# A change to a kernel

A Trainium2 kernel in raw Bass. Each change is traced through the code before it is run; then its result is given, and at the end why.

## The inputs

From the reference program:

~~~python
kernel_name = 'mk_adj_preln_d2_adj_r2_905e27'
~~~

The reference program's inputs, by name, type and shape:

~~~text
x: float32 [3327, 256]
adj: float32 [3327, 3327]
L0_gnn_W: float32 [256, 256]
L0_gnn_b: float32 [256]
L1_gnn_W1: float32 [256, 64]
L1_gnn_W2: float32 [64, 64]
L1_gnn_W3: float32 [256, 64]
L1_gnn_U1: float32 [2, 256, 256]
L1_gnn_U2: float32 [2, 256, 256]
L1_gnn_U3: float32 [2, 256, 256]
L1_gnn_gamma: float32 [256]
L1_gnn_beta: float32 [256]
~~~

## The kernel

This version passes the check below. Parts that the changes do not touch are left out, as marked.

~~~python
import math
import concourse.bass as bass
from concourse.bass import OrderedEngineSet
from concourse import mybir
from contextlib import ExitStack
FP32 = mybir.dt.float32
BF16 = mybir.dt.bfloat16
FP16 = mybir.dt.float16
I32 = mybir.dt.int32
ALU = mybir.AluOpType
ACT = mybir.ActivationFunctionType
AX = mybir.AxisListType
P = 128
N = 3327
# ... lines 15 to 17 left out
NT = (N + P - 1) // P
NP = NT * P
TAIL = N - (NT - 1) * P
# ... lines 21 to 24 left out
BITS = float(1 << 23)
FIRST_T = (0.67657238, 1.78427799)
FIRST_MEAN = (-0.63995741, -0.94682075)
TOP_BITS = 15
TOP = float(1 << TOP_BITS)
FIRST = tuple(c + TOP_BITS * (1.0 - f) for c, f in zip((24.513, -121.681), FIRST_T))
MEAN_LEAST = -30.0
EVALS_SCALAR = (2, 2)
# ... lines 33 to 36 left out
GUARD = 0.25
SETTLED = 33.0
CEILING = 1.0001 * TOP
# ... lines 40 to 59 left out
LOGIT_CHUNKS = [(c, min(CHUNK, HALF_N - c)) for c in range(0, HALF_N, CHUNK)]
NL = len(LOGIT_CHUNKS)
LOGITS_EARLY = list(range(min(2, NL)))
LOGITS_LATE = list(range(min(2, NL), NL))
# ... lines 64 to 67 left out
TEAMS = [(k, min(TEAM, NT - k)) for k in range(0, NT, TEAM)]
NTEAM = len(TEAMS)
# ... lines 70 to 73 left out
def graph_layers(nc, x, adj, w0, b0, w1, w2, w3, u1, u2, u3, gamma, beta, out):
    ctx = ExitStack()
    with ctx:
        def sb(name, shape, dt=FP32):
            return ctx.enter_context(nc.sbuf_tensor(name, shape, dt))
        def sem(name):
            return ctx.enter_context(nc.semaphore(name))
# ... lines 81 to 92 left out
        expo_all = sb("expo", [P, 2, NP])
        expo = [expo_all[:, b, :] for b in range(2)]
        natural = [expo[b][:, 0:NP // 2].bitcast(BF16) for b in range(2)]
# ... lines 96 to 100 left out
        terms = scraps[:, 0:N]
# ... lines 102 to 106 left out
        unread = sieve[:, 0:N // 4 + 1].bitcast(mybir.dt.uint8)[:, 0:N]
# ... lines 108 to 118 left out
        unused = [terms, turned[:, :].bitcast(mybir.dt.uint8)[:, 0:N]]
# ... lines 120 to 136 left out
        x1_homes = [(home.rearrange("p (t d) -> p t d", t=n), n) for home, n in (
            (expo[0][:, 0:13 * D], 13), (k_all[:, 1, 0:6 * D], 6), (k_all[:, 0, 2 * D:6 * D], 4), (late_home[:, 0:3 * D], 3))]
# ... lines 139 to 144 left out
        rstd = sb("rstd", [P, NT])
        row_n = sb("row_n", [P, NT])
        col_n = sb("col_n", [P, NT])
        deg_inv = sb("deg_inv", [P, NT])
        row_inv = sb("row_inv", [P, NT])
        col_inv = sb("col_inv", [P, NT])
        maxes = sb("maxes", [P, NL])
        below_max_all = sb("below_max", [P, 2, 2])
        neg_max = [below_max_all[:, b, 0:1] for b in range(2)]
        neg_least = [below_max_all[:, b, 1:2] for b in range(2)]
# ... lines 155 to 161 stand in the diff
        kept_inv_all = sb("kept_inv", [P, 2])
        kept_inv = [kept_inv_all[:, b:b + 1] for b in range(2)]
        found = sb("found", [P, 2, 8])
        tried = [[found[:, b, 2 * r:2 * r + 1] for r in range(2)] for b in range(2)]
        minus_under = [[found[:, b, 2 * r + 1:2 * r + 2] for r in range(2)] for b in range(2)]
        total = [found[:, b, 4:5] for b in range(2)]
        target = [found[:, b, 5:6] for b in range(2)]
        slack = [found[:, b, 6:7] for b in range(2)]
        last_cut = [found[:, b, 7:8] for b in range(2)]
        acts = sb("acts", [P, 8])
        cells = sb("cells", [P, 8])
        first = acts[:, 0:1]
        bias = acts[:, 1:2]
        signs = acts[:, 2:3]
        lack = acts[:, 3:4]
        neg_count = acts[:, 4:5]
# ... lines 178 to 189 left out
        point = points[0]
        cuts = [mine[:, 7:8], mine[:, 0:1]]
        my_total = mine[:, 4:5]
        my_target = mine[:, 5:6]
        my_slack = mine[:, 6:7]
        goal = mine[:, 3:4]
        bracket = mine[:, 8:12]
        goal_by_side = mine[:, 12:16]
        ends_t = sb("ends_t", [P, 4])
        ends_c = sb("ends_c", [P, 4])
# ... lines 200 to 206 stand in the diff
        k_other = cells[:, 2:3]
        spare = stats[:, :, :].rearrange("p t e -> p (t e)")
        rest = sb("rest", [P, BEST])
        sorted_e = sb("sorted_e", [P, MOST])
        prefix = sb("prefix", [P, MOST + 1])
        mass = prefix[:, 0:1]
        row_powers = sb("row_powers", [P, 2])
        power = row_powers[:, 0:1]
        below = row_powers[:, 1:2]
        ranks = sb("ranks", [P, 8])
        lists = [sieve[:, HALF - 3 * MOST:HALF], scraps[:, N - N % 4 - 12 * MOST:N - N % 4].bitcast(FP32)]
# ... lines 218 to 234 left out
        again = odd4[0:1, 5:6].bitcast(I32)
        odd_n = sb("odd_n", [1, 1], I32)
# ... lines 237 to 243 left out
        x_in = [sem(f"x_in_{g}") for g in range(NTEAM)]
# ... lines 245 to 267 left out
        low_second = sem("low_second")
# ... lines 269 to 284 left out
        keys_out = sem("keys_out")
        team_stored = [sem(f"team_stored_{b}") for b in range(2)]
        queries_out = sem("queries_out")
        nat_in = [sem(f"nat_in_{n}") for n in range(2)]
        s_stored = [sem(f"s_stored_{n}") for n in range(4)]
        adj_flipped = sem("adj_flipped")
        adj_moved_v = sem("adj_moved_v")
        adj_moved_s = sem("adj_moved_s")
        conv_out = sem("conv_out")
        proj_out = sem("proj_out")
        first_turned = sem("first_turned")
# ... lines 296 to 301 stand in the diff
        hi_made = sem("hi_made")
        lo_made = sem("lo_made")
        hi_turned = sem("hi_turned")
        lo_turned = sem("lo_turned")
        pv_done = [sem(f"pv_done_{n}") for n in range(2)]
        x_turned = [sem(f"x_turned_{n}") for n in range(2)]
        x_t_ready = [sem(f"x_t_ready_{n}") for n in range(2)]
        qk_step = sem("qk_step")
        u_in = [sem(f"u_in_{n}") for n in range(2)]
        s_in = [[sem(f"s_in_{n}_{b}") for b in range(2)] for n in range(2)]
# ... lines 312 to 352 left out
        V, A, G, T = nc.vector, nc.scalar, nc.gpsimd, nc.tensor
# ... lines 354 to 379 left out
        def convolve_all(eng, convolve):
            convolve(at(0, 0), at(0, 1), first=True)
            with eng.Fori(0, NT // 4) as i:
                for j in range(1, 5):
                    convolve(at(i, j), at(i, j + 1))
        def is_last(t):
            return isinstance(t, int) and t == NT - 1
        def tile3(buf, t):
            return buf[:, t, :] if isinstance(t, int) else buf[:, bass.ds(t, 1), :].rearrange("p a d -> p (a d)")
        def tile4(buf, t, part):
# ... lines 390 to 395 stand in the diff
            return ap.rearrange("p a b -> p (a b)")
        block = ctx.enter_context(nc.Block())
        @block.sync
        def _(sp):
            def spread(v):
                return v.rearrange("(a n) -> a n", a=1).broadcast_to([P, D])
            for g, (t0, n) in enumerate(TEAMS):
                full = min(n, NT - 1 - t0)
                sp.dma_start(xcur[:, t0:t0 + full, :], x[t0 * P:(t0 + full) * P, :].rearrange("(t p) d -> p t d", p=P)).then_inc(
                    x_in[g], DMA)
            sp.wait_ge(x_pad, 1)
            sp.dma_start(xcur[0:TAIL, NT - 1, :], x[(NT - 1) * P:N, :]).then_inc(x_in[NTEAM - 1], DMA)
# ... lines 408 to 416 left out
            def store_s(tile):
                t, _, _, _, q = tile
                sp.wait_ge(s_made, t + 1)
                sp.dma_start(dram_tile(s_dram, t), flat(s_buf[q][:, :, :])).then_inc(s_stored[q], DMA)
            with sp.Fori(0, NT // 4) as i:
                for j in range(4):
                    store_s(at(i, j))
            for j in range(NT % 4):
                store_s(at(NT // 4, j))
            def load_q(s, m, b):
# ... lines 427 to 433 stand in the diff
                        load_q(0, 0, b)
                sp.wait_ge(queries_out, g + 1)
                for h, k0, k1 in by_half(t0, n):
                    sp.dma_start(q_dram[0, k0:k1].rearrange("t d p -> d t p"),
                                 q_team[g % 2][DA * (1 - h):DA * (2 - h), (k0 - t0) * P:(k1 - t0) * P].rearrange(
                                     "d (t p) -> d t p", p=P)).then_inc(team_stored[g % 2], DMA)
            for q in range(4):
                sp.wait_ge(s_stored[q], DMA * ((NT + 3 - q) // 4 + 1))
            for b in range(2):
                sp.wait_ge(team_stored[b], DMA * stores_of(NTEAM + (NTEAM + b) % 2))
            for b in range(2):
                sp.dma_start(flat(s_tile[b][:, :, :]), s_dram[tile_of(0, b)]).then_inc(s_in[0][b], DMA)
            for t in range(2, 4):
                sp.wait_ge(logits_ready[0], (t - 1) * NL)
# ... lines 448 to 455 left out
            for t in range(NT):
# ... lines 457 to 460 left out
                if t + 4 < NT:
                    sp.wait_ge(logits_ready[0], (t + 3) * NL)
# ... lines 463 to 469 left out
                if t == NT - 2:
                    sp.wait_ge(logits_ready[0], NT * NL)
# ... lines 472 to 488 left out
            def load_first_result():
                sp.wait_ge(logits_ready[1], NT * NL)
# ... lines 491 to 496 left out
            def load(t, m, b):
                if is_last(t):
                    load_first_result()
                if not (isinstance(t, int) and t >= NT - 2):
                    sp.wait_ge(logits_ready[1], (t + 1) * NL)
# ... lines 502 to 504 left out
                if not is_last(t):
# ... lines 506 to 513 left out
            sp.dma_start(out[(NT - 1) * P:N, :], y_all[0:TAIL, NT - 1, :]).then_inc(out_done, DMA)
            sp.wait_ge(out_done, DMA * 3)
        @block.gpsimd
        def _(pool):
# ... lines 518 to 526 left out
            G.memset(ceiling[:, :], CEILING)
            G.memset(count_cap[:, :], float(PICKS[0]))
# ... lines 529 to 533 left out
            for slot, (of_t, of_one, way) in enumerate(((0.0, 0.0, -1.0), (0.9, 0.0, 1.0), (0.0, CEILING, 1.0), (-0.1035, 0.0, -1.0))):
# ... lines 535 to 539 left out
            for b in range(2):
                G.memset(natural[b][:, N:NP], 0.0)
            G.memset(window[:, N:NP], 0.0)
# ... lines 543 to 545 left out
            def load_adj(t, m, b):
                pool.wait_ge(adj_flipped, (t - 1) * NA + 8)
                pool.wait_ge(col_added, t + 1)
                if is_last(t):
                    G.memset(natural[b][:, :], 0.0)
                    pool.drain()
                    pool.dma_start(natural[b][0:TAIL, 0:N], adj[(NT - 1) * P:N, :]).then_inc(nat_in[b], DMA)
                else:
                    pool.dma_start(natural[b][:, 0:N], adj[bass.ds(t * P, P), :]).then_inc(nat_in[b], DMA)
            pool.wait_ge(x_in[NTEAM - 2], DMA)
# ... lines 556 to 567 left out
            for g, (t0, n) in enumerate(TEAMS):
# ... lines 569 to 571 left out
                last.then_inc(low_second, 1)
            pool.wait_ge(x1_stored, DMA * NTEAM)
# ... lines 574 to 577 left out
                for c in range(NP // LO_CHUNK):
                    cols = slice(c * LO_CHUNK, (c + 1) * LO_CHUNK)
                    if c > 0:
                        pool.drain()
                    if c % 2 == 0:
                        pool.wait_ge(hi_made, t * 2 + c // 2 + 1)
                    last = G.tensor_tensor(natural_lo[:, cols], window[:, cols], natural_hi[:, cols], ALU.subtract)
                last.then_inc(lo_made, 1)
            def add_x(t, m, b):
                pool.wait_ge(y_out[0], t + 2)
# ... lines 588 to 598 stand in the diff
                    diffused_low(t, m, b)
                if not (isinstance(t, int) and t >= NT - 2):
                    few(t + 2, b)
                if not (isinstance(t, int) and t == 0):
                    add_x(t - 1, m - 1 + b, 1 - b)
            for b in range(2):
                few(b, b)
            diffused_low(0, 0, 0)
            skewed_loop(pool, low_parts)
            add_x(NT - 1, NT // 2 - 1, 1)
# ... lines 609 to 612 left out
            def first_bracket(t, m, b):
# ... lines 614 to 619 left out
                G.tensor_scalar(span[:, :], found[:, b, 0:4:2], AIM[1] + GUARD, None, ALU.mult)
# ... lines 621 to 664 left out
        def _(act):
# ... lines 666 to 670 left out
            for g, (t0, n) in enumerate(TEAMS):
                if g + 1 < NTEAM:
                    deviation_x(g + 1)
                act.wait_ge(norm_x, g + 1)
                for t in range(t0, t0 + n):
                    A.activation(x1_all[:, t, :], xcur[:, t, :], ACT.Relu, scale=rstd[:, t:t + 1], bias=mean[:, t:t + 1])
                act.drain()
                A.activation(parts[:, t0:t0 + n, 0:D], x1_all[:, t0:t0 + n, :], ACT.Copy).then_inc(high_first, 1)
            def move_flipped(tile, g):
# ... lines 680 to 684 left out
                A.activation(flat(s_buf[q][:, k0:k0 + n, :]), flip_ps[1][:, :].bitcast(BF16)[:, 0:n * P], ACT.Copy).then_inc(adj_moved_s, 1)
            def turned_out(t):
                act.wait_ge(conv_turned, t + 1)
                A.activation(flat(xt[:, :, :]), pv_ps[:, 0:D], ACT.Copy).then_inc(conv_turned_out, 1)
            def multiplied_weights():
                act.wait_ge(w1_flipped, 1)
                A.activation(w1_turned, pv_ps[0:DA, 0:D], ACT.Copy).then_inc(w1_moved, 1)
                act.wait_ge(w12_done, 1)
                for slot in (0, 2):
                    last = A.activation(wqk[:, :, slot, :], lg[1][:, CHUNK:CHUNK + DC * DA].rearrange("p (c a) -> p c a", c=DC), ACT.Copy)
                last.then_inc(w12_out, 1)
            def convolve(tile, after, first=False):
                t, _, b, _, _ = tile
                if not first:
# ... lines 699 to 703 left out
                A.activation(y_tile[:, :], conv_ps[b][:, 0:D], ACT.Copy)
                A.activation(row_n[:, bass.ds(t, 1)], conv_ps[b][:, D:D + 1], ACT.Copy).then_inc(conv_out, 1)
                if first:
# ... lines 707 to 713 left out
            def query_key(t, m, b):
                k_rows, q_rows = slice(DA * b, DA * (b + 1)), slice(DA * (1 - b), DA * (2 - b))
                act.wait_ge(qk_step, t + 1)
                A.activation(k_all[k_rows, 1, bass.ds(m * P, P)], flip_ps[1][k_rows, 0:P], ACT.Copy)
                act.wait_ge(q_stored[1], DMA * (t + 1))
                A.activation(q_stage[q_rows, :], flip_ps[1][q_rows, 0:P], ACT.Copy).then_inc(qk_out, 1)
# ... lines 720 to 727 left out
            def queries(g):
                t0, n = TEAMS[g]
                act.wait_ge(projected, g + 1)
                if len(by_half(t0, n)) > 1:
                    act.wait_ge(keys_out, g + 1)
                if g >= 2:
                    act.wait_ge(team_stored[g % 2], DMA * stores_of(g))
                for h, k0, k1 in by_half(t0, n):
                    rows, cols = slice(DA * (1 - h), DA * (2 - h)), slice((k0 - t0) * P, (k1 - t0) * P)
                    last = A.activation(q_team[g % 2][rows, cols], flip_ps[g % 2][rows, cols], ACT.Copy)
                last.then_inc(queries_out, 1)
            def turned_x(g):
                n = TEAMS[g][1]
                act.wait_ge(first_turned, g + 1)
                A.activation(turned_team[g % 2][:, 0:n * D], lg[g % 2][:, 0:n * D], ACT.Copy).then_inc(first_x, 1)
            deviation(0)
            for g, (t0, n) in enumerate(TEAMS):
                if g + 1 < NTEAM:
                    deviation(g + 1)
                act.wait_ge(norm_ready, g + 1)
                for t in range(t0, t0 + n):
                    A.activation(xcur[:, t, :], x1_all[:, t, :], ACT.Relu, scale=rstd[:, t:t + 1], bias=mean[:, t:t + 1]).then_inc(
# ... lines 750 to 753 left out
                A.activation(parts[:, t0:t0 + n, 0:D], xcur[:, t0:t0 + n, :], ACT.Copy).then_inc(high_second, 1)
                if g >= 2:
                    queries(g - 2)
            turned_x(NTEAM - 1)
            queries(NTEAM - 2)
            queries(NTEAM - 1)
            act.wait_ge(x1_stored, DMA * NTEAM)
            for s in range(2):
                act.drain()
                r0, r1 = DA * s, DA * (s + 1)
                def exponentials(t, b):
                    act.wait_ge(logits_copied[s], t + 1)
                    A.activation(expo[b][:, 0:N], expo[b][:, 0:N], ACT.Exp, bias=neg_max[b],
                                 accum_out=total[b])
                    A.activation(centre[:, :], expo[b][:, N:N + 1], ACT.Relu, bias=neg_least[b])
                    act.drain()
                    A.activation(first[:, :], total[b].bitcast(I32), ACT.Copy, scale=FIRST_T[s], bias=(FIRST[s] + FIRST_MEAN[s] * MEAN_LEAST) * BITS)
# ... lines 771 to 790 stand in the diff
                    last = A.activation(minus_under[b][r], neg_count[:, :], ACT.Identity, scale=tried[b][r], bias=lack[:, :])
                    if s == 1 and r == 1:
                        last.then_inc(expo_ready[1], 1)
                        return
                    act.drain()
                    power, by, after = (POWER, last_bias, last_cut[b]) if r == 1 else (SCALAR_POWER[s], bias, tried[b][1])
                    A.activation(step_by[:, :], minus_under[b][r].bitcast(I32), ACT.Identity, scale=-power, bias=by[:, :])
                    act.drain()
# ... lines 799 to 804 stand in the diff
                    act.wait_ge(fb_turned[s], t + 1)
                    if s == 0:
                        act.wait_ge(lo_ready[0], t + 1)
                    A.activation(xfb[:, 0:D], s_ps[:, 0:D], ACT.Copy, scale=row_inv[:, bass.ds(tile_of(m, b), 1)])
                    last = A.activation(xfb[:, D:2 * D], s_ps[:, 0:D] if s == 0 else s_ps[:, D:2 * D], ACT.Copy,
                                        scale=col_inv[:, bass.ds(tile_of(m, b), 1)])
                    if s == 0:
                        act.drain()
                        last = A.activation(tile4(both, tile_of(m, b), 0), xfb[:, :], ACT.Copy)
                    last.then_inc(fb_ready[s], 1)
                def high_part(t):
                    act.wait_ge(probs_ready[0], t + 1)
                    act.wait_ge(hi_turned, t * DMA + DMA)
                    for h in range(2):
                        cols = slice(h * HALF, (h + 1) * HALF)
                        A.activation(natural_hi[:, cols], window[:, cols], ACT.Copy).then_inc(hi_made, 1)
                def attended(t, m, b):
                    act.wait_ge(pv_done[0], t + 1)
                    act.wait_ge(xa_stored[0][b], DMA * (m + 1))
                    A.activation(ht[b][:, :], kept_ps[0][:, 0:D], ACT.Copy, scale=kept_inv[b]).then_inc(xa_ready[0], 1)
# ... lines 825 to 827 left out
                def turned_out(t):
                    act.wait_ge(x_turned[0], t + 1)
                    A.activation(flat(xfbt[:, :, :]), flip_ps[1][:, :], ACT.Copy)
                    A.activation(flat(xt[:, :, :]), pv_ps[:, D:2 * D], ACT.Copy).then_inc(x_t_ready[0], 1)
                def result_out(t):
                    act.wait_ge(y_done[0], t + 2)
                    act.wait_ge(y_stored[0], t * DMA + DMA)
                    A.activation(y_tile[:, :], pv_ps[:, 0:D], ACT.Copy).then_inc(y_out[0], 1)
                def first_step(t, m, b):
                    more = not (isinstance(t, int) and t >= NT - 2)
                    before = None if isinstance(t, int) and t == 0 else (t - 1, m - 1 + b, 1 - b)
# ... lines 839 to 846 left out
                    if more:
                        refine(b, 0)
# ... lines 849 to 855 left out
                    if more:
                        refine(b, 1)
# ... lines 858 to 867 left out
                def step(t, m, b):
                    more = not (isinstance(t, int) and t >= NT - 2)
                    for g, (k0, n) in enumerate(P_GROUPS):
                        act.wait_ge(p_flipped, t * NG + g + 2)
                        A.activation(probs_t[:, k0 * P:(k0 + n) * P], flip_ps[g % 2][:, 0:n * P], ACT.Copy).then_inc(p_moved, 1)
                    if is_last(t):
                        act.wait_ge(var_ready, 1)
                        A.activation(rstd[:, 0:NT - 1], rstd[:, 0:NT - 1], ACT.Sqrt).then_inc(std_ready, 1)
                    if more:
                        exponentials(t + 2, b)
                        refine(b, 0)
                    act.wait_ge(pv_done[1], t + 1)
                    A.activation(ht[b][:, :], pv_ps[:, 0:D], ACT.Copy, scale=kept_inv[b]).then_inc(xa_ready[1], 1)
                    if more:
                        refine(b, 1)
# ... lines 883 to 885 left out
                    A.activation(flat(xfbt[:, :, :]), flip_ps[1][:, :], ACT.Copy)
                    A.activation(flat(xt[:, :, :]), pv_ps[:, D:2 * D], ACT.Copy).then_inc(x_t_ready[1], 1)
                    if not is_last(t):
                        diffused(t + 1, m + b, 1 - b)
                    act.wait_ge(y_done[1], t + 2)
                    y, column = tile3(y_all, tile_of(m, b)), bass.ds(tile_of(m, b), 1)
                    A.activation(y, pv_ps[:, 0:D], ACT.Copy, accum_out=y_sum[:, :]).then_inc(y_out[1], 1)
                    act.drain()
                    A.activation(mean[:, column], y_sum[:, :], ACT.Copy, scale=-1.0 / D)
                    act.drain()
                    A.activation(turned[:, 0:D], y, ACT.Square, bias=mean[:, column], accum_out=var[:, column]).then_inc(y_moments, 1)
# ... lines 897 to 903 stand in the diff
                    first_end(NT - 1, NT // 2 - 1, 1)
                else:
                    tiles_loop(act, step)
            act.wait_ge(var_ready, 2)
            A.activation(rstd[:, NT - 1:NT], rstd[:, NT - 1:NT], ACT.Sqrt).then_inc(std_ready, 1)
        @block.tensor
        def _(pe):
            pe.wait_ge(consts_ready, 1)
            pe.wait_ge(weights_in, DMA * 5)
            def turn_convolved(t):
# ... lines 914 to 947 left out
            def convolve(tile, after, first=False):
# ... lines 949 to 951 left out
                for k in range(NT):
                    if first and k in TEAM_STARTS:
                        pe.wait_ge(low_first, TEAM_STARTS.index(k) + 1)
                    if not first and k == TURN_AT:
                        turn_convolved(t - 1)
                    if not first and k == PROJECT_AT:
# ... lines 958 to 964 left out
                if first:
# ... lines 966 to 989 left out
            for g, (t0, n) in enumerate(TEAMS):
                if g + 1 < NTEAM:
                    turn_x(g + 1)
                pe.wait_ge(first_x, g + 1)
                if g >= 2:
                    pe.wait_ge(keys_out, g - 1)
                    pe.wait_ge(queries_out, g - 1)
                for h, k0, k1 in by_half(t0, n):
                    for c in range(DC):
                        last = T.matmul(flip_ps[g % 2][:, (k0 - t0) * P:(k1 - t0) * P], flat(wqk[:, c, 1 - h:3 - h, :]),
# ... lines 1000 to 1007 stand in the diff
                    pe.wait_ge(q_in[1][0], DMA * 2)
                    pe.wait_ge(qk_out, NT - 1)
                    for c in chunks:
                        c0, w = LOGIT_CHUNKS[c]
                        pe.wait_ge(logits_used[0], NT * NL + 2)
                        pe.wait_ge(logits_used[1], c + 1)
                        for h in range(2):
                            last = T.matmul(lg[c % 2][:, h * CHUNK:h * CHUNK + w], q_tile[0][DA * h:DA * (h + 1), :],
                                            k_all[DA * h:DA * (h + 1), 1, c0:c0 + w], start=True, stop=True)
                        last.then_inc(logits_ready[1], 1)
                def logits(t, b, uses, chunks):
                    pe.wait_ge(q_in[s][b], DMA * 2 * uses)
                    for c in chunks:
                        c0, w = LOGIT_CHUNKS[c]
                        pe.wait_ge(logits_used[s], t * NL + c + 1)
                        for h in range(2):
                            last = T.matmul(lg[c % 2][:, h * CHUNK:h * CHUNK + w], q_tile[b][DA * h:DA * (h + 1), :],
                                            k_all[DA * h:DA * (h + 1), s, c0:c0 + w], start=True, stop=True)
                        last.then_inc(logits_ready[s], 1)
# ... lines 1027 to 1045 left out
                def attend(t):
                    pe.wait_ge(xa_ready[0], t + 2)
                    for p, (turned_p, ready) in enumerate(((turned_hi, hi_turned), (turned_lo, lo_turned))):
                        if is_last(t):
# ... lines 1050 to 1067 left out
                def first_step(t, m, b):
                    def left(n):
                        return not isinstance(t, int) or t + n < NT
                    attend(t)
                    if left(3):
                        logits(t + 3, 1 - b, m + 2 + b, LOGITS_LATE)
# ... lines 1074 to 1080 left out
                    if left(4):
                        logits(t + 4, b, m + 3, LOGITS_EARLY)
# ... lines 1083 to 1085 left out
                def step(t, m, b):
                    more = not (isinstance(t, int) and t >= NT - 2)
                    if more:
                        logits(t + 2, b, m + 2, LOGITS_EARLY)
                    pe.wait_ge(probs_ready[1], t + 1)
                    for g, (k0, n) in enumerate(P_GROUPS):
# ... lines 1092 to 1097 left out
                        if more and g in LATE_AFTER:
                            logits(t + 2, b, m + 2, [LOGITS_LATE[LATE_AFTER.index(g)]])
# ... lines 1100 to 1104 left out
                            last = T.matmul(kept_ps[1][:, 0:D], probs_t[:, k * P:(k + 1) * P], xcur[:, k, :], start=(k == 0),
                                            stop=(k == NT - 1))
                    last.then_inc(pv_done[1], 1)
                    pe.wait_ge(fb_ready[1], t + 2)
                    turn_diffused()
                    if is_last(t):
                        turn_kept(t, b)
                    else:
                        diffuse(t + 1, 1 - b, m + 1 + b, kept=(t, b))
                    pe.wait_ge(x_t_ready[1], t + 1)
# ... lines 1115 to 1124 stand in the diff
                    pe.wait_ge(xa_in, DMA)
                pe.wait_ge(u_in[s], DMA * 3)
                if s == 0:
                    logits(2, 0, 2, LOGITS_EARLY + LOGITS_LATE)
                    logits(3, 1, 2, LOGITS_EARLY)
                    with pe.Fori(0, NT // 2 - 2) as i:
                        for b in range(2):
                            first_step(i * 2 + b, i, b)
                    for t in range(NT - 4, NT):
                        first_step(t, t // 2, t % 2)
# ... lines 1135 to 1138 left out
        def _(dve):
# ... lines 1140 to 1160 left out
            def input_moments(g):
                dve.wait_ge(x_in[g], DMA * (2 if g == NTEAM - 1 else 1))
# ... lines 1163 to 1172 left out
            for g in range(NTEAM):
                if g + 1 < NTEAM:
# ... lines 1175 to 1199 left out
            def convolve(tile, after, first=False):
                if not first:
# ... lines 1202 to 1243 left out
            def keys(g):
                t0, n = TEAMS[g]
                dve.wait_ge(projected, g + 1)
                for h, k0, k1 in by_half(t0, n):
                    rows = slice(DA * h, DA * (h + 1))
                    last = V.tensor_scalar(k_all[rows, 0, (k0 - HALF_T * h) * P:(k1 - HALF_T * h) * P],
                                           flip_ps[g % 2][rows, (k0 - t0) * P:(k1 - t0) * P], 1.0, None, ALU.mult, ALU.add,
                                           accum_out=rest[rows, g:g + 1])
                last.then_inc(keys_out, 1)
            V.memset(rest[:, 0:NTEAM], 0.0)
            dve.drain()
            result_moments(0)
            for g in range(NTEAM):
# ... lines 1257 to 1261 left out
                if g + 1 < NTEAM:
# ... lines 1263 to 1266 left out
            keys(NTEAM - 2)
            keys(NTEAM - 1)
            dve.drain()
            def exps(b, c0, c1):
                if isinstance(b, int):
                    return expo_all[:, b, c0:c1]
                return expo_all[:, bass.ds(b, 1), c0:c1].rearrange("p a n -> p (a n)")
            def exps_of_halves(b, c0, c1):
                halves = expo_all[:, :, :].rearrange("p a (h n) -> p a h n", h=2)
                if isinstance(b, int):
                    return halves[:, b, :, c0:c1]
                return halves[:, bass.ds(b, 1), :, c0:c1].rearrange("p a h n -> p (a h) n")
            def below_max(b):
                if isinstance(b, int):
                    return below_max_all[:, b, :]
                return below_max_all[:, bass.ds(b, 1), :].rearrange("p a n -> p (a n)")
            def of_two(buf, b):
                return buf[:, b:b + 1] if isinstance(b, int) else buf[:, bass.ds(b, 1)]
            def found_of(b, c0, c1):
                if isinstance(b, int):
                    return found[:, b, c0:c1]
                return found[:, bass.ds(b, 1), c0:c1].rearrange("p a n -> p (a n)")
            def lead_of(b):
                if isinstance(b, int):
                    return lead[:, b, :]
                return lead[:, bass.ds(b, 1), :].rearrange("p a n -> p (a n)")
            for s in range(2):
                def copy_logits(t, b, chunks):
                    for c in chunks:
                        c0, w = LOGIT_CHUNKS[c]
                        dve.wait_ge(logits_ready[s], t * NL + c + 1)
                        V.tensor_scalar(exps_of_halves(b, c0, c0 + w),
                                             lg[c % 2][:, :].rearrange("p (h n) -> p h n", h=2)[:, :, 0:w], 1.0, None, ALU.mult, ALU.max,
                                             accum_out=maxes[:, c:c + 1]).then_inc(logits_used[s], 1)
                    if NL - 1 not in chunks:
                        return
                    dve.drain()
                    V.tensor_reduce(out=top[:, :], in_=maxes[:, :], axis=AX.X, op=ALU.max)
                    dve.drain()
                    V.tensor_tensor(below_max(b), offsets[:, :], top.broadcast_to([P, 2]), ALU.subtract).then_inc(
                        logits_copied[s], 1)
                picks = PICKS[s]
                cut = cuts[s]
                dump = (unread, terms)[s]
                def mass_under(b, out):
                    V.scalar_tensor_tensor(out=out, in0=exps(b, 0, N), scalar=cut, in1=exps(b, 0, N),
                                           op0=ALU.is_lt, op1=ALU.mult, accum_out=under[:, :])
# ... lines 1314 to 1318 left out
                def evaluate(b):
# ... lines 1320 to 1330 left out
                    V.reciprocal(weight[:, :], reach[:, 1:2])
                    V.tensor_tensor(reach[:, 0:1], reach[:, 0:1], bracket[:, 3:4], ALU.mult)
                    V.scalar_tensor_tensor(out=settled[:, :], in0=bracket[:, 0:1], scalar=SETTLED, in1=under[:, :],
                                           op0=ALU.mult, op1=ALU.is_ge)
                    dve.drain()
                    V.scalar_tensor_tensor(out=cut, in0=weight[:, :], scalar=reach[:, 0:1], in1=bracket[:, 0:1],
# ... lines 1337 to 1340 left out
                def find_odd(flags, t):
                    if is_last(t):
# ... lines 1343 to 1355 left out
                def keep_flags(b):
                    V.tensor_tensor_scan(csum[:, 1:9], top8[:, :], top8[:, :], mass, ALU.add, ALU.max)
                    dve.drain()
                    V.tensor_scalar(keep8[:, :], csum[:, 0:8], my_target, None, ALU.is_lt)
                    dve.drain()
                def take_picked(b, t):
# ... lines 1362 to 1371 left out
                    V.tensor_tensor(below[:, :], mass, my_target, ALU.is_lt)
# ... lines 1373 to 1375 left out
                way = -(-N // ways) if s == 1 else -(-HALF // (ways // 2))
# ... lines 1377 to 1380 left out
                def rank(b):
                    if s == 0:
                        for h, (c0, c1) in enumerate(((0, HALF), (HALF, N))):
                            V.scalar_tensor_tensor(out=sieve[:, 0:c1 - c0], in0=exps(b, c0, c1), scalar=cut, in1=exps(b, c0, c1),
                                                   op0=ALU.is_lt, op1=ALU.mult, accum_out=sieved[:, h:h + 1])
# ... lines 1386 to 1394 left out
                    else:
                        mass_under(b, window[:, 0:N])
# ... lines 1397 to 1399 left out
                        for w in range(ways):
                            V.max(out=best[:, w * 8:(w + 1) * 8], in_=window[:, w * way:min((w + 1) * way, N)])
# ... lines 1402 to 1413 left out
                    V.tensor_scalar(past, prefix[:, 0:picks], my_target, None, ALU.is_ge)
                    V.scalar_tensor_tensor(out=taken, in0=prefix[:, 0:picks], scalar=my_target, in1=sorted_e[:, 0:picks],
                                           op0=ALU.is_lt, op1=ALU.mult, accum_out=taken_sum[:, :])
                    dve.drain()
                    V.tensor_tensor_reduce(out=junk, in0=past, in1=sorted_e[:, 0:picks], scale=1.0, scalar=0.0,
                                           op0=ALU.mult, op1=ALU.max, accum_out=below[:, :])
# ... lines 1420 to 1422 left out
                    V.tensor_scalar(junk, taken, below[:, :], 0.0, ALU.is_equal, ALU.add, accum_out=tied[:, :])
                    V.tensor_scalar(rest[:, 0:ways], eighths, below[:, :], 0.0,
                                    ALU.is_gt, ALU.add, accum_out=crowded[:, :])
                    dve.drain()
                def flag(ties):
# ... lines 1428 to 1430 left out
                    V.tensor_scalar(equal, ranks[:, :], tied, below[:, :], ALU.is_lt, ALU.mult)
# ... lines 1432 to 1434 left out
                def take_ties(b):
                    if isinstance(b, int):
                        V.match_replace(out=window[:, 0:N], in_to_replace=equal, in_values=exps(b, 0, N), imm_value=TAKE)
                    else:
                        with dve.If(b < 1):
                            V.match_replace(out=window[:, 0:N], in_to_replace=equal, in_values=exps(0, 0, N), imm_value=TAKE)
                        with dve.Else():
                            V.match_replace(out=window[:, 0:N], in_to_replace=equal, in_values=exps(1, 0, N), imm_value=TAKE)
# ... lines 1443 to 1449 left out
                def move_cut(b):
                    V.tensor_scalar(cut, cut, CEILING, None, ALU.min)
                    dve.drain()
                    V.tensor_scalar(weight[:, :], cut, MARGIN, my_slack, ALU.mult, ALU.add)
# ... lines 1454 to 1461 left out
                    V.tensor_scalar(reach[:, 1:2], weight[:, :], under[:, :], cut, ALU.mult, ALU.mult)
                    dve.drain()
                    V.tensor_scalar(reach[:, 1:2], reach[:, 1:2], CEILING, None, ALU.min)
# ... lines 1465 to 1468 left out
                def climb(b):
                    for grow in CLIMB:
                        mass_under(b, dump)
                        dve.drain()
                        V.tensor_scalar(weight[:, :], under[:, :], my_slack, grow - 1.0, ALU.is_le, ALU.mult)
                        dve.drain()
                        V.scalar_tensor_tensor(out=cut, in0=weight[:, :], scalar=cut, in1=cut, op0=ALU.mult,
                                               op1=ALU.add)
                        dve.drain()
                    mass_under(b, dump)
                    dve.drain()
                    V.tensor_scalar(settled[:, :], under[:, :], my_slack, None, ALU.is_le)
                    dve.drain()
                    V.copy_predicated(cut, settled[:, :], ceiling[:, :])
# ... lines 1483 to 1504 stand in the diff
                        take_ties(b)
                    else:
                        dve.wait_ge(lo_turned, t * DMA + DMA)
                        take_above(b, False, 0, N // 2)
                    sum_kept()
                    dve.wait_ge(flags_in[s], DMA * (t + 1))
                    V.tensor_reduce(out=odd_n[:, :], in_=flags_row[s][0:1, 0:TAIL if is_last(t) else P], axis=AX.X, op=ALU.max)
                    dve.drain()
                    take_above(b, s == 1, 0 if s == 1 else N // 2, N)
                    left = dve.alloc_register(nc.get_next_instruction_name() + "_left")
# ... lines 1515 to 1517 left out
                    with dve.Else():
                        dve.drain()
                        V.memset(tries, TRIES)
                        if s == 0:
                            V.tensor_tensor(astray[:, :], astray[:, :], tied, ALU.subtract)
                            V.tensor_scalar(equal, ranks[:, :], tied, below[:, :], ALU.is_lt, ALU.mult)
# ... lines 1524 to 1543 left out
                        take_above(b, True, 0, N)
                        dve.drain()
                        dve.reg_load(left, odd_n[0:1, 0:1])
                        with dve.While(left):
                            climb(b)
                            mass_under(b, window[:, 0:N])
# ... lines 1550 to 1553 left out
                            V.tensor_tensor(below[:, :], mass, my_target, ALU.is_lt)
# ... lines 1555 to 1557 left out
                            with dve.While(left):
                                V.max(out=top8[:, :], in_=window[:, 0:N])
# ... lines 1560 to 1563 left out
                            V.scalar_tensor_tensor(out=window[:, 0:N], in0=window[:, 0:N], scalar=0.0, in1=exps(b, 0, N),
                                                   op0=ALU.max, op1=ALU.subtract, accum_out=kept[:, :])
# ... lines 1566 to 1570 left out
                    if not (isinstance(t, int) and t >= NT - 2):
                        copy_logits(t + 2, b, LOGITS_EARLY)
                if s == 0:
                    V.tensor_reduce(out=k_sums[:, :], in_=rest[:, 0:NTEAM], axis=AX.X, op=ALU.add)
                else:
                    dve.wait_ge(qk_out, NT - 1)
                    V.tensor_reduce(out=under[:, :], in_=k_all[:, 1, 0:HALF_N - P], axis=AX.X, op=ALU.add)
                    copy_logits(0, 0, range(NL - 1))
                    dve.wait_ge(qk_out, NT + 1)
                    V.tensor_reduce(out=k_sums[:, :], in_=k_all[:, 1, HALF_N - P:HALF_N - 1], axis=AX.X, op=ALU.add)
                    dve.drain()
                    V.tensor_tensor(k_sums[:, :], k_sums[:, :], under[:, :], ALU.add)
                    dve.drain()
                    V.tensor_tensor(k_sums[0:DA, :], k_sums[0:DA, :], k_all[0:DA, 1, HALF_N - 1:HALF_N], ALU.add)
                dve.drain()
                V.tensor_copy(k_other[DA:P, :], k_sums[0:DA, :])
                dve.drain()
                V.tensor_scalar(k_all[DA:P, s, HALF_N - 1:HALF_N], k_sums[DA:P, :], k_other[DA:P, :], 1.0 / N, ALU.add,
# ... lines 1589 to 1594 stand in the diff
                    with dve.Fori(0, 2) as b:
                        step(i * 2 + b, i, b)
                for b in range(2):
                    step(NT - 2 + b, NT // 2 - 1, b)
            dve.wait_ge(y_moments, NT - 1)
            V.tensor_scalar(rstd[:, 0:NT - 1], var[:, 0:NT - 1], 1.0 / D, EPS, ALU.mult, ALU.add).then_inc(var_ready, 1)
            dve.wait_ge(x1_in, DMA * len(x1_homes))
            dve.wait_ge(gamma_in, DMA * 2)
            for home, n in x1_homes:
                V.tensor_tensor(home, home, over_tiles(beta_sb, n), ALU.add)
# ... lines 1605 to 1626 left out
def kernel(**inputs):
# ... lines 1628 to 1636 left out
    args.append(nc.dram_tensor("result", (N, D), FP32, kind="ExternalOutput").ap())
# ... lines 1638 to 1640 left out
~~~

## The check

Each version is built for the chip and then run in the instruction-level simulator with its race detector on. The run must end, and the outputs must be finite and agree with the reference within bounds. A version can fail by a data race, a semaphore race, a deadlock, NaN or inf, wrong values, a read of memory that it has not written, or a refusal by the build. The simulator fills memory that was never written with NaN and refuses most reads of bytes that still belong to an earlier tile.

## Change 1, to the kernel above

~~~diff
--- before.py
+++ after.py
@@ -155,7 +155,7 @@
         row_scalars = sb("row_scalars", [P, 8])
         offsets = row_scalars[:, 0:2]
         centre = row_scalars[:, 2:3]
-        whole_row = row_scalars[:, 3:4]
+        whole_row = [row_scalars[:, 3:4], row_scalars[:, 7:8]]
         astray = row_scalars[:, 4:5]
         ceiling = row_scalars[:, 5:6]
         count_cap = row_scalars[:, 6:7]
@@ -200,7 +200,9 @@
         sides = sb("sides", [P, 4])
         which = sb("which", [P, 8], I32)
         reach = sb("reach", [P, 2])
-        weight = sb("weight", [P, 1])
+        weight = sb("weight", [P, 2])
+        lower_count = weight[:, 1:2]
+        weight = weight[:, 0:1]
         under = sb("under", [P, 1])
         settled = sb("settled", [P, 1], I32)
         k_sums = cells[:, 1:2]
@@ -296,6 +298,8 @@
         logits_ready = [sem(f"logits_ready_{n}") for n in range(2)]
         logits_copied = [sem(f"logits_copied_{n}") for n in range(2)]
         cut_ready = sem("cut_ready")
+        tried_ready = sem("tried_ready")
+        counted = sem("counted")
         expo_ready = [sem(f"expo_ready_{n}") for n in range(2)]
         probs_ready = [sem(f"probs_ready_{n}") for n in range(2)]
         p_moved = sem("p_moved")
@@ -390,6 +394,8 @@
             if isinstance(t, int):
                 return buf[:, t, part, :]
             return buf[:, bass.ds(t, 1), part:part + 1, :].rearrange("p a q d -> p (a q d)")
+        def sampled(s, r):
+            return 2 if s == 0 and r == 0 else 1
         def dram_tile(buf, t):
             return buf[t] if isinstance(t, int) else buf[bass.ds(t, 1)].rearrange("a p n -> (a p) n")
         def flat(ap):
@@ -427,7 +433,7 @@
                 for h in range(2):
                     sp.dma_start(q_tile[b][DA * h:DA * (h + 1), :], dram_tile(q_dram[s], tile_of(m, b))).then_inc(q_in[s][b], DMA)
             for g, (t0, n) in enumerate(TEAMS):
-                if g == NTEAM - 1:
+                if g == NTEAM - 2:
                     for b in range(2):
                         sp.wait_ge(team_stored[b], DMA * stores_of(g + (g + b) % 2))
                     for b in range(2):
@@ -588,11 +594,11 @@
                 G.tensor_tensor(y_tile[:, :], y_tile[:, :], tile3(xcur, tile_of(m, b)), ALU.add).then_inc(x_added, 1)
             def few(t, b):
                 pool.wait_ge(expo_ready[0], t + 1)
-                G.tensor_tensor(whole_row[:, :], last_cut[b], count_cap[:, :], ALU.mult)
+                G.tensor_tensor(whole_row[b], last_cut[b], count_cap[:, :], ALU.mult)
                 pool.drain()
-                G.tensor_scalar(whole_row[:, :], whole_row[:, :], target[b], None, ALU.is_ge)
+                G.tensor_scalar(whole_row[b], whole_row[b], target[b], None, ALU.is_ge)
                 pool.drain()
-                G.tensor_scalar(last_cut[b], whole_row[:, :], CEILING, last_cut[b], ALU.mult, ALU.max).then_inc(cut_ready, 1)
+                G.tensor_scalar(last_cut[b], whole_row[b], CEILING, last_cut[b], ALU.mult, ALU.max).then_inc(cut_ready, 1)
             def low_parts(t, m, b):
                 probs_low(t)
                 if not (isinstance(t, int) and t == 0):
@@ -771,20 +777,28 @@
                     A.activation(slack[b], total[b], ACT.Copy, scale=1.0 - NUCLEUS)
                     A.activation(target[b], total[b], ACT.Copy, scale=NUCLEUS)
                     act.drain()
-                    A.activation(tried[b][0].bitcast(I32), centre[:, :], ACT.Identity, scale=FIRST_MEAN[s] * BITS,
-                                 bias=first[:, :])
+                    last = A.activation(tried[b][0].bitcast(I32), centre[:, :], ACT.Identity, scale=FIRST_MEAN[s] * BITS,
+                                        bias=first[:, :])
+                    if isinstance(t, int) and t == 0:
+                        last.then_inc(tried_ready, 1)
                     A.activation(bias[:, :], slack[b].bitcast(I32), ACT.Copy, scale=SCALAR_POWER[s],
                                  bias=SCALAR_POWER[s] * ((SCALAR_AIM[s] - (1 - s)) * BITS - 256.0 * BITS))
                     act.drain()
-                def refine(b, r):
-                    every = 2 if s == 0 and r == 0 else 1
+                def refine(b, r, halved=False):
+                    every = sampled(s, r)
                     seen, sample = unused[s][:, 0:-(-N // every)], expo[b][:, 0:N:every]
-                    A.activation(seen, sample, ACT.Sign, scale=-1.0, bias=tried[b][r], accum_out=signs[:, :])
+                    if not halved:
+                        A.activation(seen, sample, ACT.Sign, scale=-1.0, bias=tried[b][r], accum_out=signs[:, :])
                     if s == 0 and r == 1:
                         A.activation(goal_at[:, :], tried[b][1], ACT.Identity, scale=AIM[0] + GUARD, bias=slack[b])
                     act.drain()
                     A.activation(seen, sample, ACT.Relu, scale=-1.0, bias=tried[b][r], accum_out=lack[:, :])
-                    A.activation(neg_count[:, :], signs[:, :], ACT.Copy, scale=-0.5, bias=-(-(-N // every)) / 2.0 - GUARD / every)
+                    if halved:
+                        act.wait_ge(counted, 2 * s + r + 1)
+                        A.activation(neg_count[:, :], lower_count, ACT.Copy, scale=-1.0, bias=-GUARD / every)
+                    else:
+                        A.activation(neg_count[:, :], signs[:, :], ACT.Copy, scale=-0.5,
+                                     bias=-(-(-N // every)) / 2.0 - GUARD / every)
                     if s == 0 and r == 1:
                         A.activation(last_bias[:, :], goal_at.bitcast(I32), ACT.Copy, scale=POWER, bias=-POWER * 256.0 * BITS)
                     act.drain()
@@ -799,6 +813,8 @@
                     last = A.activation(after.bitcast(I32), tried[b][r].bitcast(I32), ACT.Identity, bias=step_by[:, :])
                     if r == 1:
                         last.then_inc(expo_ready[0], 1)
+                    elif halved:
+                        last.then_inc(tried_ready, 1)
                     act.drain()
                 def diffused(t, m, b):
                     act.wait_ge(s_done[s], t + 3)
@@ -897,7 +913,7 @@
                 for t in range(2):
                     exponentials(t, t)
                     for r in range(EVALS_SCALAR[s]):
-                        refine(t, r)
+                        refine(t, r, halved=(t == 0))
                 diffused(0, 0, 0)
                 if s == 0:
                     skewed_loop(act, first_step)
@@ -1000,8 +1016,6 @@
                                         turned_team[g % 2][:, (c * n + k0 - t0) * P:(c * n + k1 - t0) * P],
                                         start=(c == 0), stop=(c == DC - 1))
                 last.then_inc(projected, 1)
-            pe.wait_ge(queries_out, NTEAM)
-            pe.wait_ge(low_second, NTEAM)
             for s in range(2):
                 r0, r1 = DA * s, DA * (s + 1)
                 def next_logits(chunks):
@@ -1115,10 +1129,17 @@
                     pe.wait_ge(y_loaded[1], DMA * (t + 1))
                     T.matmul(pv_ps[:, 0:D], ident[:, :], y_in[:, :], start=True, stop=False)
                     products(t, True)
+                if s == 0:
+                    for c in range(NL - 1):
+                        pe.wait_ge(keys_out, NTEAM - 2 + c)
+                        logits(0, 0, 1, [c])
                 pe.wait_ge(k_mean, s + 1)
                 for t in range(2):
-                    logits(t, t, 1, [NL - 1] if s == 1 and t == 0 else LOGITS_EARLY + LOGITS_LATE)
-                if s == 1:
+                    logits(t, t, 1, [NL - 1] if t == 0 else LOGITS_EARLY + LOGITS_LATE)
+                if s == 0:
+                    pe.wait_ge(queries_out, NTEAM)
+                    pe.wait_ge(low_second, NTEAM)
+                else:
                     pe.wait_ge(lo_ready[0], NT + 1)
                 diffuse(0, 0, 1)
                 if s == 1:
@@ -1483,22 +1504,18 @@
                     dve.drain()
                 def step(t, m, b):
                     other = 1 - b if isinstance(b, int) else dve.snap(b * -1 + 1)
+                    if not is_last(t):
+                        copy_logits(t + 1, other, LOGITS_LATE)
                     if s == 0:
                         dve.wait_ge(cut_ready, t + 1)
                         V.tensor_copy(mine[:, 4:8], found_of(b, 4, 8))
+                        dve.drain()
                     else:
                         dve.wait_ge(lead_ready, t + 1)
                         V.tensor_copy(mine[:, :], lead_of(b))
-                    dve.drain()
-                    if s == 1:
-                        if not is_last(t):
-                            copy_logits(t + 1, other, LOGITS_LATE)
-                    if s == 1:
+                        dve.drain()
                         evaluate(b)
                         dve.wait_ge(p_flipped, t * NG + 1)
-                    else:
-                        if not is_last(t):
-                            copy_logits(t + 1, other, LOGITS_LATE)
                     rank(b)
                     flag(s == 1).then_inc(flags_ready[s], 1)
                     if s == 1:
@@ -1589,6 +1606,11 @@
                                 ALU.mult).then_inc(k_mean, 1)
                 copy_logits(0, 0, [NL - 1] if s == 1 else LOGITS_EARLY + LOGITS_LATE)
                 copy_logits(1, 1, LOGITS_EARLY)
+                for r in range(EVALS_SCALAR[s]):
+                    every = sampled(s, r)
+                    dve.wait_ge(tried_ready, 2 * s + r + 1)
+                    V.tensor_scalar(dump[:, 0:-(-N // every)], expo[0][:, 0:N:every], tried[0][r], None, ALU.is_lt, ALU.add,
+                                    accum_out=lower_count).then_inc(counted, 1)
                 if s == 1:
                     dve.wait_ge(lo_turned, DMA * (NT + 1))
                 with nc.Fori(0, NT // 2 - 1, engines=OrderedEngineSet([dve.engine]), head_slot={dve.engine: 0}) as i:
~~~

### Trace

1. Diff, in order.
- `whole_row` becomes two columns of `row_scalars`, 3 and 7.
- `weight` grows to [P,2]; column 1 is `lower_count`.
- Semaphores `tried_ready` and `counted` are added.
- `sampled(s, r)` returns 2 or 1.
- SP runs its first `load_q` at `g == NTEAM - 2`.
- `few` uses `whole_row[b]`.
- ACT: `exponentials` at t=0 increments `tried_ready`; `refine` gains `halved`.
- PE: the `queries_out` and `low_second` waits move behind the first logits; chunks 0..NL-2 of tile 0 are issued on partial `keys_out`.
- DVE: `copy_logits(t + 1, other, LOGITS_LATE)` moves ahead of the `cut_ready`/`lead_ready` wait; a counting loop precedes the steps.

2. Scalars. Columns 0 to 6 of `row_scalars` are named, so column 7 is free among the printed names. `few` writes `whole_row[b]` before it reads it, with drains between. `b` already indexes the Python list `last_cut`, so indexing another list is legal. `weight[:, :]` on the AP is still [P,1]. Growth is 4 bytes per partition.

3. New semaphores, counted by hand. With `EVALS_SCALAR = (2, 2)`, DVE waits `tried_ready` at 2s+r+1: 1, 2, 3, 4. Producers for s=0 are `exponentials(0,0)` (1) and `refine(0,0,halved)` through `elif halved` (2); r=1 increments `expo_ready[0]`. For s=1: exponentials (3), r=0 (4), while r=1 returns early. `isinstance(t, int) and t == 0` keeps later calls from adding. `counted` goes 1, 2, 3, 4 and ACT waits for 2s+r+1. Each has one producer engine and one waiter, alternating strictly. The counts agree.

4. Does the count equal the old expression? Old: signs = lower − upper, and −0.5·signs − n/2 − GUARD/every = −lower − GUARD/every without ties. New: −lower − GUARD/every. For s=0, r=0, n is 1664, and `dump[:, 0:1664]` matches `expo[0][:, 0:3327:2]`. `is_lt` with `ALU.add` and `accum_out` has the form that `keys` uses. `signs` is unwritten when halved, but its only printed reader is the other branch. Value preserved.

5. Are the operands of the count ordered? `expo[0]` is written by Exp; `act.drain()` follows, then `tried[b][0]` is written by the instruction that carries the increment. `tried[0][1]` likewise carries it. The Trainium skill's PSUM page states that an engine-attached increment fires at completion, so the wait covers the scalar. ACT reads `lower_count` after `counted`; the r=1 overwrite waits for `tried_ready` 2, which lies behind ACT's drain after that read. `weight` column 0 is different bytes.

6. Does `dump` collide with ACT's `seen`? s=0: DVE writes `unread` (`sieve`) and ACT writes `terms`. s=1: DVE writes `terms` and ACT writes `turned`. They are disjoint. Later `rank(0)` rewrites `sieve` after `cut_ready` 1, itself after `expo_ready[0]`, itself after `counted` 2. In s=1 the count precedes `lo_turned >= DMA*(NT+1)`. Is `scraps` part of that transposed source? In s=0 ACT writes `terms` for tile t+2 while the transposes run, so bytes 0:N of `scraps` cannot be the transposed source. The last s=0 ACT write to `terms` precedes `expo_ready[0]` NT, hence DVE's last step of s=0.

7. Is a key chunk read before it exists? NT=26, HALF_T is 13, HALF_N is 1664. The sizes TEAM=4 and CHUNK=512 stand in omitted lines; one bank holds 512 fp32, and with those sizes NTEAM=7 and NL=4. Chunk 0 holds tiles 0–3 and 13–16; tile 16 is in team 4, so `keys_out` must be 5, which is NTEAM−2+0. Chunk 1 needs tile 20, team 5: 6. Chunk 2 needs tile 24, team 6: 7. Chunk 3, with the padding column 1663 written by the mean, stays behind `k_mean`. The formula matches exactly.

8. `load_q` at g=5: b=0 waits on `stores_of(6)`, b=1 on `stores_of(5)`. The name and its uses imply counts of earlier stores of that parity, covering teams 0–4. Tiles 0 and 13 lie in teams 0 and 3. All issued stores of each parity are awaited in full, so no partial DMA count satisfies the wait. An alias of `q_tile` would stand in omitted lines.

9. The moved PE waits. The logits write only `lg`, whose previous reader `turned_x` is covered by `first_x` up to NTEAM in the projection loop. `queries` reads `flip_ps`, not `lg`. `low_second` concerns the low parts for `diffuse`, and both waits still precede `diffuse(0, 0, 1)`. `copy_logits` can now write `expo` before the last queries and low parts. ACT's reads of `x1_all` precede the turned x and projections PE already waited on. ACT's `x1_stored` wait comes after its last `queries_out`, so the removed waits never carried it.

10. Deadlock? `logits_used` waits run t·NL+c+1, which implies two initial credits. Chunk 2 of tile 0 needs 3, hence one copy; DVE copies only after incrementing `k_mean`, which needs only `keys`, not PE's later work. Tile 1 chunk 3 needs 8 = 2+4+2, which the prologue copies supply. ACT's `exponentials(0,0)` needs `logits_copied` 1, given before the count loop. `exponentials(1,1)` needs 2, given in DVE step 0 after the loop, and by then ACT waits only there. No cycle.

11. The moved late copy. Between the old and new positions DVE only waits and copies `mine`; it signals nothing there. Both waits precede `rank` either way, so no new cycle appears. At t=0 it copies tile 1, at t=2 tile 3, whose late chunks PE issues in `first_step(0)`; at t=25 it is skipped. It writes `expo[other]`, whose old ACT readers finished before `cut_ready`/`lead_ready` of step t−1. The copy into `mine` is still drained before `rank` or `evaluate`.

12. Weighing: no printed line yields a fault. The riskiest new access is the early read of `k_all` in chunk 0, closed by `pe.wait_ge(keys_out, NTEAM - 2 + c)`. The remaining risk is aliasing in omitted allocations of `sieve` or `q_tile`. The forecast is a pass.

Verdict before the run: it passes the check (chance of passing: 80 in 100).

### Result

The version passed the check. It also gave the right result on a Trainium2 chip.

## Why change 1 passed

A near version failed with a data race:

~~~text
RaceCondition: Single-core race (core 0)
WRITE(row_scalars) without proper synchronization with prior op READ(row_scalars) which is Pool instruction #125, but this WRITE is only synchronized with Pool instructions through #124.
Prior Instruction I-737 :  PL TensorScalarPtr out=[dt.float32@found_set+7:[[16, 128], [1, 1]]] in=[dt.float32@row_scalars_set+3:[[8, 128], [1, 1]], 32771.2768, dt.float32@found_set+7:[[16, 128], [1, 1]]] op0=AluOpType.mult reverse0=False op1=AluOpType.max reverse1=False apply_transpose=False is_tensor_scalar_addr=False is_scalar_tensor_tensor=False is_tensor_tensor_scan=False negate_second_output=False  update:S[cut_ready]++1
[cut]
~~~

From that version to this one:

~~~diff
--- before.py
+++ after.py
@@ -156,5 +156,5 @@
         offsets = row_scalars[:, 0:2]
         centre = row_scalars[:, 2:3]
-        whole_row = row_scalars[:, 3:4]
+        whole_row = [row_scalars[:, 3:4], row_scalars[:, 7:8]]
         astray = row_scalars[:, 4:5]
         ceiling = row_scalars[:, 5:6]
@@ -595,9 +595,9 @@
             def few(t, b):
                 pool.wait_ge(expo_ready[0], t + 1)
-                G.tensor_tensor(whole_row[:, :], last_cut[b], count_cap[:, :], ALU.mult)
+                G.tensor_tensor(whole_row[b], last_cut[b], count_cap[:, :], ALU.mult)
                 pool.drain()
-                G.tensor_scalar(whole_row[:, :], whole_row[:, :], target[b], None, ALU.is_ge)
+                G.tensor_scalar(whole_row[b], whole_row[b], target[b], None, ALU.is_ge)
                 pool.drain()
-                G.tensor_scalar(last_cut[b], whole_row[:, :], CEILING, last_cut[b], ALU.mult, ALU.max).then_inc(cut_ready, 1)
+                G.tensor_scalar(last_cut[b], whole_row[b], CEILING, last_cut[b], ALU.mult, ALU.max).then_inc(cut_ready, 1)
             def low_parts(t, m, b):
                 probs_low(t)
~~~

The likeliest break was between two consecutive `few` calls on Pool. The last instruction of `few(0, 0)` reads `whole_row`; the first of `few(1, 1)` writes it. No `pool.drain()` stands between them, only `pool.wait_ge(expo_ready[0], t + 1)`.

Before the change that wait was enough. DVE's step 0 waited `cut_ready` 1 before `copy_logits(t + 1, other, LOGITS_LATE)`, so `logits_copied[0]` 2, then `exponentials(1, 1)` and `expo_ready[0]` 2, all followed the end of `few(0, 0)`. The change moves the copy ahead of the `cut_ready` wait, and the chain is gone.

The line that holds is `whole_row = [row_scalars[:, 3:4], row_scalars[:, 7:8]]`: the two calls use columns 3 and 7. Column 3 is next used by `few(2, 0)`, after the drains inside `few(1, 1)`.

With one column the checker reports a write to `row_scalars` that is synchronized through Pool #124, against a read by #125. I-737 reads `row_scalars_set+3` and `found_set+7`, and updates `cut_ready`: the last line of `few` for b=0. The writer is not named; likely it is the `G.tensor_tensor` of `few(1, 1)`. The rule comes from the message: a later write needs synchronization with the earlier Pool read. The near version on a chip: not run.

The trace in hindsight. The forecast was right. The deciding hazard was missed, though. Step 2 checked `few` only within one call ("with drains between"). Step 11 found the moved copy harmless for `expo` and for cycles, but did not follow `logits_copied[0]` 2 through `expo_ready[0]` 2 to Pool, where it had ordered two `few` calls. Step 12 therefore named the early read of `k_all` as riskiest.

Steps 3 and 10 recount correctly: `tried_ready` 1 to 4, and 8 = 2+4+2. Step 7 rests on guessed TEAM and CHUNK, step 6 on unprinted aliasing of `scraps`, step 8 on the unprinted `stores_of`. The pass settles the doubts on `sieve` and `q_tile` for the simulator.

To carry over. When a wait or a signalling call moves on one engine, follow its semaphore through the other engines and check whether it also ordered back-to-back uses of a shared scratch column there, such as the last read of one Pool call against the first write of the next.
